# A change to a kernel

A Trainium2 kernel in raw Bass. Each change is traced through the code before it is run; then its result is given, and at the end why.

## The inputs

From the reference program:

~~~python
kernel_name = 'mk_gnn_resnorm_d4_gnn_r16_f038f3'
~~~

The reference program's inputs, by name, type and shape:

~~~text
x: float32 [6250, 32]
src: int32 [200000]
dst: int32 [200000]
edge_attr_32: float32 [200000, 32]
edge_weight: float32 [200000]
L1_gnn_lin0_w: float32 [32, 32]
L1_gnn_lin0_b: float32 [32]
L1_gnn_en1_w: float32 [128, 32]
L1_gnn_en1_b: float32 [128]
L1_gnn_en2_w: float32 [1024, 128]
L1_gnn_en2_b: float32 [1024]
L1_gnn_conv_bias: float32 [32]
L1_gnn_gru_wih: float32 [96, 32]
L1_gnn_gru_whh: float32 [96, 32]
L1_gnn_gru_bih: float32 [96]
L1_gnn_gru_bhh: float32 [96]
L2_gnn_weight: float32 [32, 32]
L2_gnn_bias: float32 [32]
~~~

## The kernel

This version passes the check below. Parts that the changes do not touch are left out, as marked.

~~~python
from contextlib import ExitStack, contextmanager
import concourse.bass as bass
from concourse import mybir
from concourse.alu_op_type import AluOpType as ALU
F32 = mybir.dt.float32
BF16 = mybir.dt.bfloat16
F16 = mybir.dt.float16
I32 = mybir.dt.int32
U32 = mybir.dt.uint32
ACT = mybir.ActivationFunctionType
AX = mybir.AxisListType.X
P = 128
NODES, D, EDGES, K = 6250, 32, 200000, 128
EQ, ET = 125, 1600
NQ, NM = 98, 64
WN = 8
NC = NM // WN
NB, PW = 4, 16
HI, LO = 49, 16
NW = HI * LO
# ... lines 21 to 28 stand in the diff
GATE = 4 * D
META = 5
ROW = META + D
STEPS0, STEPS1, ALPHA, EPS = 3, 6, 0.9, 1e-5
ST, SBODIES = 16, 50
HT, HBODIES = 40, 20
RT = ET // 16
# ... lines 36 to 39 left out
def phase(nc, *names):
    with ExitStack() as ctx:
        sems = [ctx.enter_context(nc.semaphore(n)) for n in names]
        with nc.Block() as block:
            yield (block, *sems)
        nc.gpsimd.dma_reset()
        for s in sems:
            nc.gpsimd.sem_clear(s)
        nc.all_engine_barrier()
class Chain:
    def __init__(self, eng, sem, base=0):
        self.eng, self.sem, self.base, self.n = eng, sem, base, 0
    def __call__(self, ins):
# ... lines 53 to 64 stand in the diff
def hold(eng, sem):
    eng.sem_inc(sem, 1)
class Mem:
    pass
def load_nodes(sp, dst, dram, sem):
    sp.dma_start(dst[0:FULL, :], dram[0:FULL * NM, :].rearrange("(q m) f -> q (m f)", m=NM)).then_inc(sem, 16)
    sp.dma_start(dst[FULL:FULL + 1, 0:REST * D],
                 dram[FULL * NM:NODES, :].rearrange("(q m) f -> q (m f)", q=1)).then_inc(sem, 16)
# ... lines 73 to 75 left out
        def _(sp):
            sp.dma_start(m.src[:, :], src.rearrange("(q t) -> q t", t=ET)).then_inc(edges_in, 16)
            sp.dma_start(m.dst[:, :], dst.rearrange("(q t) -> q t", t=ET)).then_inc(edges_in, 16)
            sp.dma_start(m.wcol[:, :], weight.rearrange("(q t) -> q t", t=ET)).then_inc(edges_in, 16)
            sp.wait_ge(edges_in, 48)
        @block.gpsimd
        def _(pool):
            nc.gpsimd.iota(m.iota_i[:, :], [[1, NW]], base=0, channel_multiplier=0).then_inc(iotas, 1)
            nc.gpsimd.iota(m.pcol_i[:, :], [[1, 1]], base=0, channel_multiplier=1).then_inc(iotas, 1)
# ... lines 85 to 119 left out
def count_windows(nc, m):
    with phase(nc, "hots", "counted", "stored", "filled", "turned", "copied") as (
# ... lines 122 to 136 left out
        def _(pe):
            for k in range(8):
# ... lines 139 to 141 left out
                for j in range(4):
                    c = (k % 4) * 4 + j
                    mm = nc.tensor.transpose(m.ps_g[0:RT, k % 4, j * EQ:(j + 1) * EQ], digit[:, c * RT:(c + 1) * RT],
                                             m.ident[0:EQ, 0:EQ])
                mm.then_inc(turned, 1)
            for g in range(2):
                half = slice(g * P, (g + 1) * P)
                mm = nc.tensor.matmul(m.ps_count[:, half], m.zero_b[0:1, 0:HI], m.zero_b[0:1, 0:P],
                                      start=True, stop=False, skip_group_check=True)
            mm.then_inc(counted, 2)
            with pe.Fori(0, HBODIES) as i:
                for h in range(2):
                    pe.wait_ge(hots, i * 4 + h * 2 + 2)
                    for t in range(HT):
                        g = (h * HT + t) % ST
                        mm = nc.tensor.matmul(m.ps_count[:, g * LO:(g + 1) * LO], m.hot_hi[h][:, t, :],
                                              m.hot_lo[h][:, t, :], start=False, stop=False, skip_group_check=True)
                    mm.then_inc(counted, 1)
            for g in range(2):
                half = slice(g * P, (g + 1) * P)
                mm = nc.tensor.matmul(m.ps_count[:, half], m.zero_b[0:1, 0:HI], m.zero_b[0:1, 0:P],
# ... lines 163 to 165 left out
        def _(act):
            for k in range(8):
                act.wait_ge(turned, k + 1)
                nc.scalar.activation(m.rows_t[:, k, :], m.ps_g[0:RT, k % 4, 0:4 * EQ], ACT.Copy).then_inc(copied, 1)
# ... lines 170 to 184 left out
def place_windows(nc, m):
    with phase(nc, "placed", "scanned", "split_up", "numbered", "kept") as (
            block, placed, scanned, split_up, numbered, kept):
        @block.vector
        def _(dve):
# ... lines 190 to 200 left out
            dve.sem_inc(scanned, 1)
# ... lines 202 to 208 left out
            do(V.tensor_scalar_add(m.first[:, :], m.first[:, :], float(PAD)))
            for c in range(OC):
                do(V.tensor_scalar_add(m.tnum[:, :], m.pcol[:, :], float(OQ * c)))
                do(V.tensor_scalar(b[0:OQ, :], m.first[0:OQ, :], m.tnum[0:OQ, 0:1], None, ALU.is_le))
                do(V.tensor_reduce(m.begun[:, :], b[0:OQ, :], AX, ALU.add))
                do(V.tensor_tensor(m.row_of[:, c:c + 1], m.tnum[0:OQ, :], m.begun[:, :], ALU.subtract))
# ... lines 215 to 220 stand in the diff
                do(V.tensor_tensor(m.starts[:, g * LO:(g + 1) * LO], m.starts[:, (g - 1) * LO:g * LO],
                                   m.count[:, (g - 1) * LO:g * LO], ALU.add))
        @block.sync
        def _(sp):
            sp.wait_ge(scanned, 1)
            sp.dma_start(m.row_dram.unsqueeze(0), m.first_slot[0:1, :]).then_inc(split_up, 16)
# ... lines 227 to 237 stand in the diff
               "scat_a", "scat_b", "win_a", "win_b", "own", "win_ready", "held_sp", "held_pool") as (
            block, row_meta, hots, compared, based, added, taken, started, used, attr_a, attr_b, scat_a, scat_b,
            win_a, win_b, own, win_ready, held_sp, held_pool):
        attr_in, scattered, win_in = (attr_a, attr_b), (scat_a, scat_b), (win_a, win_b)
        @block.sync
        def _(sp):
            for i in peeled(sp, SBODIES):
                for h in range(2):
                    half = i * 2 + h
                    sp.wait_ge(compared, half * ST + ST)
                    hold(sp, held_sp)
                    sp.wait_ge(hots, half * 5 + 5)
                    hold(sp, held_sp)
                    part = bass.ds(half * ST * EQ, ST * EQ)
                    sp.dma_start(m.win_row[h], m.win_rows[part].unsqueeze(0).broadcast_to([EQ, ST * EQ])).then_inc(
                        win_in[h], 16)
                    sp.dma_start(m.whi_row[h], m.whi_rows[part].unsqueeze(0).broadcast_to([HI, ST * EQ])).then_inc(
# ... lines 255 to 257 left out
                    sp.dma_start(m.rows[h][:, :, META:ROW],
                                 attr_v[:, bass.ds(i * 2 * ST + h * ST, ST), :]).then_inc(attr_in[h], 16)
# ... lines 260 to 273 left out
        def _(dve):
# ... lines 275 to 297 left out
            def place(i, half, h):
# ... lines 299 to 329 left out
        def _(pe):
            mm = nc.tensor.matmul
# ... lines 332 to 335 left out
            with pe.Fori(0, SBODIES) as i:
                for h in range(2):
                    half = i * 2 + h
# ... lines 339 to 358 left out
        def _(act):
            with act.Fori(0, SBODIES) as i:
                for h in range(2):
                    act.wait_ge(added, i * 2 + h + 1)
                    nc.scalar.activation(m.start_sb[h], m.ps_start, ACT.Copy).then_inc(started, 1)
def unpack_rows(nc, m):
    slots_v = m.slots.rearrange("(s t) r -> s (t r)", t=TP)
    with phase(nc, "rows_a", "rows_b", "rows_c", "rows_d", "meta_kept", "masked", "degs", "deg_sb",
               "deg_out_a", "deg_out_b", "deg_out_c", "deg_out_d", "held_sp") as (block, *sems):
        rows_in, (meta_kept, masked, degs, deg_sb), deg_out, held_sp = sems[0:4], sems[4:8], sems[8:12], sems[12]
        @block.sync
        def _(sp):
            with sp.Fori(0, BODIES) as i:
                for h in range(L):
                    n = i * L + h
                    sp.wait_ge(meta_kept, n * 2 + 2)
                    hold(sp, held_sp)
                    sp.wait_ge(degs, n + 1)
                    hold(sp, held_sp)
                    sp.dma_start(m.rowin[h], slots_v[:, bass.ds(n * TC * ROW, TC * ROW)]).then_inc(rows_in[h], 16)
        @block.vector
        def _(dve):
            V = nc.vector
            dve.sem_inc(meta_kept, 2 * L)
            with dve.Fori(0, BODIES) as i:
                for h in range(L):
                    n = i * L + h
                    dve.wait_ge(rows_in[h], i * 16 + 16)
                    rows = m.rowin[h].rearrange("s (t r) -> s t r", r=ROW)
# ... lines 388 to 392 left out
                    V.tensor_tensor(m.mask[h], rows[:, :, 1].unsqueeze(2).broadcast_to([P, TC, WN]),
                                    m.node1[:, :].unsqueeze(1).broadcast_to([P, TC, WN]),
                                    ALU.is_equal).then_inc(masked, 1)
        @block.tensor
        def _(pe):
            pe.sem_inc(degs, L)
            with pe.Fori(0, BODIES) as i:
                for h in range(L):
                    n = i * L + h
                    rows = m.rowin[h].rearrange("s (t r) -> s t r", r=ROW)
                    pe.wait_ge(rows_in[h], i * 16 + 16)
                    pe.wait_ge(masked, n + 1)
# ... lines 405 to 410 left out
        def _(act):
            act.sem_inc(deg_sb, 2)
            for i in peeled(act, BODIES):
                for h in range(L):
# ... lines 415 to 417 left out
                    nc.scalar.activation(m.deg_s[h], m.ps_deg[h % 2], ACT.Copy).then_inc(deg_sb, 1)
                    act.wait_ge(deg_sb, n + 3)
                    act.dma_start(m.deg_dram[:, bass.ds(n * TC * WN, TC * WN)], m.deg_s[h]).then_inc(deg_out[h], 16)
# ... lines 421 to 428 stand in the diff
        @block.vector
        def _(dve):
            V = nc.vector
# ... lines 432 to 437 stand in the diff
                V.tensor_scalar(m.into[ch % 2], m.rows_f[0:OQ, :], m.row_of[:, ch:ch + 1], None,
                                ALU.is_equal).then_inc(placed, 1)
            dve.wait_ge(summed, OC)
            for b in range(4):
                V.tensor_copy(m.src_c[:, b * (JT // 4):(b + 1) * (JT // 4)],
                              m.ps_g[:, b, 0:JT // 4]).then_inc(moved, 1)
            dve.wait_ge(moved, 4)
        @block.tensor
        def _(pe):
            def turn_chunk(ch):
                if ch >= 2:
# ... lines 449 to 454 stand in the diff
                    turn_chunk(ch + 1)
                pe.wait_ge(turned_sb, ch + 1)
                pe.wait_ge(placed, ch + 1)
                for b in range(4):
                    mm = nc.tensor.matmul(m.ps_g[:, b, 0:JT // 4], m.src_turned[ch % 2],
                                          m.into[ch % 2][:, b * (JT // 4):(b + 1) * (JT // 4)],
                                          start=(ch == 0), stop=(ch == OC - 1))
                mm.then_inc(summed, 1)
        @block.scalar
        def _(act):
            for ch in range(OC):
                act.wait_ge(turned, ch + 1)
                if ch >= 2:
                    act.wait_ge(summed, ch - 1)
                nc.scalar.activation(m.src_turned[ch % 2], m.ps_s2[ch % 2][0:OQ, 0:P], ACT.Copy).then_inc(turned_sb, 1)
def owner_of(own, c):
    return own.rearrange("t (q c) -> t c q", c=NC)[:, c, :]
def own_tiles(nc, m, dve, own, named, used):
    for ch in range(OC):
        if ch >= 2:
            dve.wait_ge(used, ch - 1)
        nc.vector.tensor_scalar(own[ch % 2], m.iota[0:OQ, :], m.win_of[:, ch:ch + 1], None, ALU.is_equal).then_inc(named, 1)
def node_degrees(nc, m):
    with phase(nc, "deg_in", "named", "summed", "copied", "rooted", "own") as (
            block, deg_in, named, summed, copied, rooted, own):
        @block.sync
        def _(sp):
            for j in range(3):
                sp.dma_start(m.deg_t[:, :, j * WN:(j + 1) * WN],
                             m.deg_dram[j, :].rearrange("(ch t n) -> t ch n", t=OQ, n=WN)).then_inc(deg_in, 16)
        @block.tensor
        def _(pe):
            pe.wait_ge(deg_in, 48)
            for ch in range(OC):
                pe.wait_ge(named, ch + 1)
                for c in range(NC):
                    mm = nc.tensor.matmul(m.ps_degree[:, c * 3 * WN:(c + 1) * 3 * WN], owner_of(m.own_e[ch % 2], c),
                                          m.deg_t[:, ch, :], start=(ch == 0 and c == 0), stop=(ch == OC - 1),
                                          skip_group_check=True)
                mm.then_inc(summed, 1)
        @block.vector
        def _(dve):
# ... lines 497 to 499 left out
            dve.wait_ge(summed, OC)
# ... lines 501 to 508 left out
            dve.sem_inc(copied, 1)
# ... lines 510 to 514 left out
        def _(act):
            act.wait_ge(copied, 1)
            nc.scalar.activation(m.deg_w, m.deg_w, ACT.Sqrt, scale=2.0 ** 30).then_inc(rooted, 1)
            for x in (m.inv_self, m.inv_in, m.inv_out):
                nc.scalar.activation(x, x, ACT.Sqrt).then_inc(rooted, 1)
def rows_of_batch(nc, m, i, h, q):
    first = h * TC + q * TS
    table = bass.at_runtime_partition(m.row_at[0:1, first:first + TS], i)
    _, rows = nc.values_load_multi_w_load_instructions(
# ... lines 524 to 541 stand in the diff
                            f(i, i * L + h - lag, h - lag)
                        elif not is_first(i):
                            f(i - 1, i * L + h - lag, h - lag + L)
            if tail is not None:
                tail()
            for late in range(max(lag for _, lag in steps)):
                for f, lag in steps:
                    if lag > late:
                        h = L + late - lag
# ... lines 551 to 623 stand in the diff
            pe.sem_inc(summed, L)
            pe.sem_inc(folded, L)
# ... lines 626 to 632 stand in the diff
                    s = mm(m.ps_s[:, a, :, :], m.xs[h][:, a * P:(a + 1) * P], m.mask[h][:, 4 * a:4 * a + 4, :],
                           start=True, stop=True)
                s.then_inc(summed, 1)
            def group(matmuls, pair):
                for x in matmuls:
                    d, j = x // 4, x % 4
                    last = mm(m.ps_pj[D * j:D * (j + 1), :], m.en2[:, x, :], m.g[pair][:, x, :, :],
                              start=(d == 0), stop=(d == D // 4 - 1))
                return last
            def outer(i, n, h):
                pe.wait_ge(eh_in[h % 2], i * 32 + h // 2 * 16 + 16)
                for u in range(U):
                    if u % (U // 2) == 0:
                        pe.wait_ge(made, 2 * n + u // (U // 2) + 1 + 2 * L)
                    pe.wait_ge(g_sb, n * U + u + 1)
# ... lines 648 to 651 left out
                    o.then_inc(g_done, 1)
                    if is_first(i) and h < 2:
                        continue
                    if u == U // 2 - 1:
                        if h % 2 == 0:
                            pe.wait_ge(g_sb, n * U + 4)
                            pe.wait_ge(pj_sb, n + 2)
                        first = (h % 2) * D // 2
                        last = group(range(first, first + D // 2), 1 - h // 2)
                        if h % 2 == 1:
                            last.then_inc(grouped, 2)
            def last_group():
                pe.wait_ge(g_sb, BODIES * L * U + 4)
                pe.wait_ge(pj_sb, BODIES * L + 2)
                group(range(D), 1).then_inc(grouped, 2)
            def fold(i, n, h):
                pe.wait_ge(s_sb, n * 4 + 5)
                pe.wait_ge(pj_sb, n - h % 2 + 6)
                pe.wait_ge(out_sb, n + 1)
                mm(m.ps_out, m.pj[h // 2][:, (h % 2) * P:(h % 2 + 1) * P], m.fold, start=True, stop=False)
                mm(m.ps_out, m.s[h], after, start=False, stop=True).then_inc(folded, 1)
            skewed(pe, (fold, 4), (sum_rows, 0), (outer, 0), tail=last_group)
        @block.scalar
        def _(act):
            copy = ACT.Copy
            act.sem_inc(s_sb, 1)
            act.sem_inc(out_sb, 1)
            act.sem_inc(g_sb, 4)
            act.sem_inc(pj_sb, 4)
            def copy_sums(i, n, h):
                act.wait_ge(summed, n + 1 + L)
                act.wait_ge(folded, n + 1)
                for j in range(4):
# ... lines 685 to 696 stand in the diff
                act.wait_ge(grouped, n + 5)
                act.wait_ge(folded, n - 3 + L)
                nc.scalar.activation(m.pj[h // 2], m.ps_pj, copy).then_inc(pj_sb, 2)
            def store(i, n, h):
                act.wait_ge(folded, n + 1 + L)
                wait_after_first(act, stored[h], i * 16)
# ... lines 703 to 709 stand in the diff
    GT, GJ = 16 * TC, 16 * JC
    per = 2 if weight is not None else 1
    with phase(nc, "idx_a", "idx_b", "idx_c", "idx_d", "got_a", "got_b", "got_c", "got_d", "put_a", "put_b", "put_c",
               "put_d", "in_a", "in_b", "in_c", "in_d", "st_a", "st_b", "st_c", "st_d", "masked", "summed", "s_sb",
               "folded", "out_sb", "landed", "held_sp", "held_pool", "attr_a", "attr_b", "eh_a", "eh_b", "unpacked", "turned",
               "turned_sb", "encoded", "biased", "relu") as (block, *sems):
        idx_in, got, put, loaded, stored = (sems[4 * k:4 * k + 4] for k in range(5))
        masked, summed, s_sb, folded, out_sb, landed, held_sp, held_pool = sems[20:28]
        attr_in, eh_out, (unpacked, turned, turned_sb, encoded, biased, relu) = sems[28:30], sems[30:32], sems[32:38]
        slots_v = m.slots.rearrange("(s t) r -> s (t r)", t=TP)
        def skewed(eng, *steps, bodies=BODIES):
# ... lines 721 to 733 left out
        def _(pool):
            for i in peeled(pool, JBODIES):
                for h in range(L):
                    pool.wait_ge(idx_in[h], i * 16 + 16)
                    wait_after_first(pool, put[h], i * 16)
# ... lines 739 to 746 left out
        def _(act):
            def prefetch(i, n, h):
                wait_after_first(act, got[h], i * GJ)
                act.dma_start(m.idx[h], m.src_c[:, bass.ds(n * JC, JC)]).then_inc(idx_in[h], 16)
            def keep(i, n, h):
                act.wait_ge(got[h], i * GJ + GJ)
                act.dma_start(m.xg_dram[:, bass.ds(n * JC * D, JC * D)], m.xg[h]).then_inc(put[h], 16)
                act.wait_ge(put[h], i * 16 + 16)
                act.sem_inc(landed, 1)
            skewed(act, (prefetch, 0), (keep, 2), bodies=JBODIES)
        @block.sync
        def _(sp):
            def fetch(i, n, h):
                for q in range(2):
                    rows = rows_of_batch(nc, m, i, h, q)
# ... lines 762 to 769 left out
            def store(i, n, h):
# ... lines 771 to 792 left out
        def _(dve):
# ... lines 794 to 796 left out
            def meta(n, word):
                return m.meta_t[:, bass.ds(n * TC * 3, TC * 3)].rearrange("s (t r) -> s t r", r=3)[:, :, word]
# ... lines 799 to 806 left out
            def copy_sums(i, n, h):
                dve.wait_ge(summed, n + 1 + L)
                dve.wait_ge(folded, n + 1)
                for j in range(4):
                    rows = slice(D * j, D * (j + 1))
# ... lines 812 to 846 left out
        def _(pe):
            mm = nc.tensor.matmul
# ... lines 849 to 880 left out
def add_tiles(nc, m):
    with phase(nc, "parts_a", "parts_b", "parts_c", "parts_d", "named", "agg") as (block, *sems):
# ... lines 883 to 885 left out
        def _(sp):
            parts = m.part_dram.rearrange("(ch t n) o -> t ch (n o)", t=OQ, n=WN)
            for j in range(4):
                a, b = bounds[j], bounds[j + 1]
                sp.dma_start(m.parts[:, a:b, :], parts[:, a:b, :]).then_inc(parts_in[j], 16)
        @block.vector
        def _(dve):
            own_tiles(nc, m, dve, m.own_p, named, agg)
        @block.tensor
        def _(pe):
            for ch in range(OC):
                if ch in bounds:
                    pe.wait_ge(parts_in[bounds.index(ch)], 16)
                pe.wait_ge(named, ch + 1)
                for c in range(NC):
                    mm = nc.tensor.matmul(m.agg_of[c], owner_of(m.own_p[ch % 2], c), m.parts[:, ch, :],
                                          start=(ch == 0 and c % 2 == 0), stop=(ch == OC - 1),
                                          skip_group_check=True)
                mm.then_inc(agg, 1)
            pe.wait_ge(agg, OC)
def by_node(x, rows=NM):
    return x.unsqueeze(2).broadcast_to([NQ, rows, D])
def by_feature(x, rows=NM):
# ... lines 909 to 912 left out
    V = nc.vector
# ... lines 914 to 934 left out
        def _(dve):
            do = Chain(dve, cleared)
            for t in (m.x, m.en1, m.lin0, m.gru_i, m.gru_h):
                do(nc.vector.memset(t, 0.0))
# ... lines 939 to 946 left out
            def spread(x, rows, times):
                return x.unsqueeze(0).unsqueeze(0).broadcast_to([rows, times, x.shape[0]])
# ... lines 949 to 969 left out
        def _(dve):
            do = Chain(dve, own)
            V = nc.vector
            do(V.tensor_tensor(m.gate_b[:, 0:2 * D], m.bias_i[:, 0:2 * D], m.bias_h[:, 0:2 * D], ALU.add))
            do(V.tensor_copy(m.gate_b[:, 2 * D:3 * D], m.bias_i[:, 2 * D:3 * D]))
            do(V.tensor_copy(m.gate_b[:, 3 * D:GATE], m.bias_h[:, 2 * D:3 * D]))
# ... lines 976 to 979 left out
            def _(dve):
                do = Chain(dve, own)
                do(nc.vector.tensor_tensor(feats(m.y), feats(src), by_node(m.inv_w), ALU.mult))
                dve.sem_inc(ready, 1)
            @block.sync
            def _(sp):
                store_nodes(sp, m, m.y, ready, stored)
# ... lines 987 to 1004 left out
            def _(sp):
                store_nodes(sp, m, m.y, ready, stored)
# ... lines 1007 to 1015 left out
        def _(dve):
            layer_norm(nc, m, Chain(dve, own), to_act, from_act, m.x, m.h)
        @block.scalar
        def _(act):
            root_for_norm(nc, m, act, to_act, from_act)
def turn(nc, m, pe, x, out_i, turned, turned_sb):
    for c in range(NB):
# ... lines 1023 to 1025 left out
        for j in range(4):
            mm = nc.tensor.transpose(m.ps_s2[s % 2][:, j * NQ:(j + 1) * NQ], x[:, (4 * c + j) * P:(4 * c + j + 1) * P],
# ... lines 1028 to 1035 left out
def first_state(nc, m):
    with phase(nc, "turned", "turned_sb", "out_ps", "biased", "ready", "stored") as (
            block, turned, turned_sb, out_ps, biased, ready, stored):
        @block.tensor
        def _(pe):
            turn(nc, m, pe, m.x, 0, turned, turned_sb)
            pe.wait_ge(turned_sb, NB)
            for c in range(NB):
                for j in range(4):
                    mm = nc.tensor.matmul(m.agg[c][:, j * P:(j + 1) * P], m.turned_m[:, 4 * c + j, :], m.lin0,
                                          start=True, stop=True)
            mm.then_inc(out_ps, 1)
        @block.scalar
        def _(act):
            copy_turned(nc, m, act, m.turned_m, 0, turned, turned_sb)
            act.wait_ge(biased, NB)
            nc.scalar.activation(m.h, m.h, ACT.Relu).then_inc(ready, 1)
        @block.vector
        def _(dve):
            dve.wait_ge(out_ps, 1)
            for c in range(NB):
                nc.vector.tensor_tensor(feats(m.h[:, c * PW * D:(c + 1) * PW * D]), feats(m.agg[c]),
                                        by_feature(m.lin0_b, PW), ALU.add).then_inc(biased, 1)
        @block.sync
        def _(sp):
            store_nodes(sp, m, m.h, ready, stored)
# ... lines 1062 to 1112 left out
        def _(sp):
            store_nodes(sp, m, m.h, ready, stored)
# ... lines 1115 to 1124 left out
        def _(dve):
            Chain(dve, own)(nc.vector.tensor_tensor(feats(m.y), feats(m.x), by_node(by), ALU.mult))
            dve.sem_inc(ready, 1)
        @block.sync
        def _(sp):
            store_nodes(sp, m, m.y, ready, stored)
# ... lines 1131 to 1136 left out
        def _(dve):
            V = nc.vector
            do = Chain(dve, own)
            for c in range(NB):
                do(V.tensor_tensor(feats(m.h[:, c * PW * D:(c + 1) * PW * D]), feats(m.agg[c]),
                                   by_node(m.inv_in[:, c * PW:(c + 1) * PW], PW), ALU.mult))
            do(V.tensor_tensor(feats(m.h), feats(m.h), by_feature(m.b2), ALU.add))
            do(V.tensor_scalar_max(m.h, m.h, 0.0))
# ... lines 1145 to 1151 left out
        def _(dve):
            V = nc.vector
            do = Chain(dve, own)
            for c in range(NB):
                part = slice(c * PW * D, (c + 1) * PW * D)
                do(V.tensor_tensor(m.h[:, part], m.agg[c], m.y[:, part], ALU.add))
            do(V.tensor_tensor(feats(m.h), feats(m.h), by_node(m.inv_self), ALU.mult))
    norm_phase(nc, m)
def store_result(nc, m, out):
    with phase(nc, "stored") as (block, stored):
        @block.sync
        def _(sp):
            sp.dma_start(out[0:FULL * NM, :].rearrange("(q m) f -> q (m f)", m=NM),
                         m.x[0:FULL, :]).then_inc(stored, 16)
            sp.dma_start(out[FULL * NM:NODES, :].rearrange("(q m) f -> q (m f)", q=1),
                         m.x[FULL:FULL + 1, 0:REST * D]).then_inc(stored, 16)
            sp.wait_ge(stored, 32)
def build(nc, x, src, dst, attr, weight, w, out):
    m = Mem()
    with ExitStack() as whole:
        def make(stack):
            def sb(name, shape, dt=F32, halves=0):
                if halves:
                    return [stack.enter_context(nc.sbuf_tensor(f"sb_{name}{i}", shape, dt))[:] for i in range(halves)]
                return stack.enter_context(nc.sbuf_tensor(f"sb_{name}", shape, dt))[:]
            return sb
        sb = make(whole)
        dram = lambda name, shape, dt=F32: nc.dram_tensor(name, shape, dt, kind="Internal").ap()
        m.slots = dram("slots", [P * TP, ROW])
        m.eh_dram = dram("eh", [P, TP * K])
        m.node_dram = dram("node_rows", [NQ * NM, D])
        m.part_dram = dram("parts", [TP * WN, D])
# ... lines 1184 to 1190 stand in the diff
        m.ps_g = banks4
        m.agg = [banks4[0:NQ, c, :] for c in range(NB)]
        m.agg_of = [banks4[0:NQ, c // 2, (c % 2) * WN * D:(c % 2 + 1) * WN * D] for c in range(NC)]
        m.ps_pair = [banks4[:, b, :].rearrange("k (t i n) -> k t i n", t=2, n=WN) for b in range(4)]
        m.ps_s = banks_s[:, 0, 0:TC * WN].rearrange("p (a j n) -> p a j n", j=4, n=WN)
# ... lines 1196 to 1198 left out
        m.mask_ps = [banks_p[:, 1, h * TC * WN:(h + 1) * TC * WN].rearrange("p (t n) -> p t n", n=WN) for h in range(L)]
        m.ps_p2 = [banks_p[0:NQ, h, :] for h in range(2)]
        m.ps_count = banks_s[0:HI, 0, 0:ST * LO]
        m.ps_src = banks_s[0:NQ, 1, 0:NM]
        m.ps_base = [banks4[0:EQ, b, 0:ST * LO] for b in range(2)]
        m.ps_start = banks4[0:HI, 2, 0:ST * LO]
# ... lines 1205 to 1213 stand in the diff
        m.deg_w, m.positive, m.inv_w, m.inv_self, m.inv_in, m.inv_out, m.stat = (
            sb(n, [NQ, NM]) for n in ("deg_w", "positive", "inv_w", "inv_self", "inv_in", "inv_out", "stat"))
        with ExitStack() as setup:
            sb = make(setup)
            m.win, m.whi, m.wlo, m.shi, m.slo = (sb(n, [EQ, ET]) for n in ("win", "whi", "wlo", "shi", "slo"))
            m.meta = sb("meta", [EQ, ET * META])
            m.pcol = sb("pcol", [P, 1])
            m.before = sb("before", [P, P])
            m.zero_b = sb("zero_b", [1, P], BF16)
            m.count, m.starts, m.total = sb("count", [HI, ST * LO]), sb("starts", [HI, ST * LO]), sb("total", [HI, LO])
            m.zeros = sb("zeros", [P, OQ * ROW])
            with ExitStack() as stage:
                sb = make(stage)
                m.src, m.dst, m.tmp_i, m.key_i = (sb(n, [EQ, ET], I32) for n in ("src", "dst", "tmp_i", "key_i"))
                m.wcol = sb("wcol", [EQ, ET])
                m.iota_i, m.pcol_i = sb("iota_i", [P, NW], I32), sb("pcol_i", [P, 1], I32)
                prepare_edges(nc, m, src, dst, weight)
            with ExitStack() as stage:
                sb = make(stage)
# ... lines 1233 to 1239 stand in the diff
                count_windows(nc, m)
                place_windows(nc, m)
            with ExitStack() as stage:
                sb = make(stage)
                m.start_sb = sb("start_sb", [HI, ST * LO], halves=2)
# ... lines 1245 to 1248 left out
                m.ahead, m.win_now = sb("ahead", [EQ, ST], halves=2), sb("win_now", [EQ, ST], halves=2)
# ... lines 1250 to 1252 left out
                m.rows = sb("rows", [EQ, ST, ROW], halves=2)
# ... lines 1254 to 1259 left out
        sb = make(whole)
        m.src_c, m.meta_t = sb("src_c", [P, JT], U32), sb("meta_t", [P, TP * 3])
        m.mask = sb("mask", [P, TC, WN], halves=L)
        eh = sb("eh_sb", [P, 2, TC * K])
        m.eh = [eh[:, h] for h in range(2)]
# ... lines 1265 to 1269 left out
        m.gru_i, m.gru_h = sb("gru_i", [P, 4 * GATE]), sb("gru_h", [P, 4 * GATE])
        m.bias_i, m.bias_h, m.gate_b = (sb(n, [NQ, k]) for n, k in (("bias_i", 96), ("bias_h", 96), ("gate_b", GATE)))
        load_everything(nc, m, x, w)
        with ExitStack() as encode:
# ... lines 1274 to 1279 stand in the diff
            m.deg_t = sb("deg_t", [OQ, OC, 3 * WN])
            m.own_e = sb("own_e", [OQ, NW], halves=2)
            unpack_rows(nc, m)
            close_up_sources(nc, m)
# ... lines 1284 to 1291 stand in the diff
        m.parts = g[0:OQ, 0].rearrange("p i t n -> p (i t n)")[:, 0:OC * WN * D].rearrange("p (ch x) -> p ch x", ch=OC)
        m.gates = g[0:NQ, 1].rearrange("p i t n -> p (i t n)")
        m.s_diag = sb("s", [P, TC // 4, 4, WN], halves=L)
        m.s = [x.rearrange("p a j n -> p (a j n)") for x in m.s_diag]
        m.part = sb("part", [P, D], halves=L)
        m.pj = sb("pj", [P, 2 * P], halves=2)
        spread = spread.rearrange("p h t i n -> p (h t i n)")
# ... lines 1299 to 1305 left out
            def _(dve):
                do = Chain(dve, own)
                for x in m.s:
                    do(nc.vector.memset(x, 0.0))
# ... lines 1310 to 1314 left out
def kernel(x, src, dst, edge_attr_32, edge_weight, L1_gnn_lin0_w, L1_gnn_lin0_b, L1_gnn_en1_w, L1_gnn_en1_b,
# ... lines 1316 to 1322 left out
    def put(name, a):
        arrays[name] = np.ascontiguousarray(a)
        return nc.dram_tensor(name, arrays[name].shape, mybir.dt.from_np(arrays[name].dtype), kind="ExternalInput").ap()
# ... lines 1326 to 1339 left out
~~~

## The check

Each version is built for the chip and then run in the instruction-level simulator with its race detector on. The run must end, and the outputs must be finite and agree with the reference within bounds. A version can fail by a data race, a semaphore race, a deadlock, NaN or inf, wrong values, a read of memory that it has not written, or a refusal by the build. The simulator fills memory that was never written with NaN and refuses most reads of bytes that still belong to an earlier tile.

## Change 1, to the kernel above

~~~diff
--- before.py
+++ after.py
@@ -21,8 +21,10 @@
 TC, L, BODIES = 16, 4, 38
 TP = L * TC * BODIES
 TS = TC // 2
-JC, JBODIES, JL = 8, 49, 32
+JC, JBODIES = 8, 49
 JT = L * JC * JBODIES
+RING = 64
+AT = TS + 1
 EC, BATCHES = 8, L * BODIES
 OQ, OC = 128, 19
 PAD = TP - (EDGES - 1) // P - NW
@@ -53,12 +55,15 @@
         self.n += 1
         ins.then_inc(self.sem, 1)
         self.eng.wait_ge(self.sem, self.base + self.n)
-def peeled(eng, count, ahead=1):
+def peeled(eng, count, ahead=1, behind=0):
     yield from range(ahead)
-    with eng.Fori(ahead, count) as i:
+    with eng.Fori(ahead, count - behind) as i:
         yield i
+    yield from range(count - behind, count)
 def is_first(i):
     return isinstance(i, int) and i == 0
+def is_last(i, count):
+    return isinstance(i, int) and i == count - 1
 def wait_after_first(eng, sem, value):
     if not is_first(value):
         eng.wait_ge(sem, value)
@@ -215,6 +220,8 @@
                 do(V.tensor_scalar(m.win_of[:, c:c + 1], m.begun[:, :], -1.0, float(NW), ALU.mult, ALU.add))
             do(V.tensor_scalar(m.row_of[:, :], m.row_of[:, :], float(1 - PAD), 0.0, ALU.add, ALU.max))
             do(V.tensor_copy(m.row_of_i[:, :], m.row_of[:, :]))
+            do(V.tensor_scalar(m.ring_of_i[:, :], m.row_of_i[:, :], RING - 1, 5, ALU.bitwise_and, ALU.logical_shift_left))
+            do(V.tensor_scalar(m.block_of_i[:, :], m.row_of_i[:, :], 3, 0xff, ALU.logical_shift_right, ALU.bitwise_and))
             dve.sem_inc(numbered, 1)
             dve.wait_ge(split_up, 32)
             for g in range(1, ST):
@@ -227,11 +234,16 @@
             sp.wait_ge(split_up, 16)
             sp.dma_start(m.starts[:, 0:LO], m.row_dram.rearrange("(h l) -> h l", l=LO)).then_inc(split_up, 16)
             sp.wait_ge(numbered, 1)
-            sp.dma_start(m.row_of_dram.rearrange("(ch t) -> t ch", t=OQ), m.row_of_i[:, :],
+            for kept_in, numbers in ((m.row_of_dram, m.row_of_i), (m.ring_of_dram, m.ring_of_i), (m.block_of_dram, m.block_of_i)):
+                sp.dma_start(kept_in.rearrange("(ch t) -> t ch", t=OQ), numbers[:, :],
+                             allow_slow_non_contiguous=True).then_inc(kept, 16)
+            sp.wait_ge(kept, 48)
+            sp.dma_start(m.row_at[:, :], m.row_of_dram.rearrange("(i k) -> i k", k=L * TC)).then_inc(kept, 16)
+            halves = m.ring_at.rearrange("i (g a) -> i g a", a=AT)
+            sp.dma_start(halves[:, :, 0:TS], m.ring_of_dram.rearrange("(i g e) -> i g e", g=2 * L, e=TS)).then_inc(kept, 16)
+            sp.dma_start(halves[:, :, TS:AT], m.block_of_dram.rearrange("(i g e) -> i g e", g=2 * L, e=TS)[:, :, TS - 1:TS],
                          allow_slow_non_contiguous=True).then_inc(kept, 16)
-            sp.wait_ge(kept, 16)
-            sp.dma_start(m.row_at[:, :], m.row_of_dram.rearrange("(i k) -> i k", k=L * TC)).then_inc(kept, 16)
-            sp.wait_ge(kept, 32)
+            sp.wait_ge(kept, 96)
 def scatter_rows(nc, m, attr):
     attr_v = attr.rearrange("(q t) f -> q t f", t=ET)
     with phase(nc, "row_meta", "hots", "compared", "based", "added", "taken", "started", "used", "attr_a", "attr_b",
@@ -421,8 +433,16 @@
             for h in range(L):
                 act.wait_ge(deg_out[h], BODIES * 16)
 def close_up_sources(nc, m):
-    with phase(nc, "numbers", "counted", "turned", "turned_sb", "placed", "summed", "moved") as (
-            block, numbers, counted, turned, turned_sb, placed, summed, moved):
+    with phase(nc, "numbers", "counted", "turned", "turned_sb", "placed", "summed", "moved", "reached", "totalled",
+               "rounded", "kept") as (
+            block, numbers, counted, turned, turned_sb, placed, summed, moved, reached, totalled, rounded, kept):
+        @block.sync
+        def _(sp):
+            sp.wait_ge(rounded, 3)
+            sp.dma_start(m.need_dram.unsqueeze(0), m.need_i[:, :]).then_inc(kept, 16)
+            sp.wait_ge(kept, 16)
+            sp.dma_start(m.need_at[:, :], m.need_dram.rearrange("(i k) -> i k", k=L)).then_inc(kept, 16)
+            sp.wait_ge(kept, 32)
         @block.gpsimd
         def _(pool):
             nc.gpsimd.iota(m.rows_i[:, :], [[1, JT]], base=0, channel_multiplier=0).then_inc(numbers, 1)
@@ -432,6 +452,15 @@
             dve.wait_ge(numbers, 1)
             V.tensor_copy(m.rows_f[:, :], m.rows_i[:, :]).then_inc(counted, 1)
             dve.wait_ge(counted, 1)
+            ends = m.rows_f.rearrange("p (b e) -> p b e", e=JC)[0:OQ, :, JC - 1]
+            V.memset(m.ones[:, :], 1.0).then_inc(reached, 1)
+            for ch in range(OC):
+                V.tensor_scalar(m.reached[:, ch, :], ends, m.row_of[:, ch:ch + 1], None, ALU.is_ge).then_inc(reached, 1)
+            dve.wait_ge(totalled, 1)
+            do = Chain(dve, rounded)
+            do(V.tensor_scalar_add(m.need_f[:, :], m.ps_need, -1.0))
+            do(V.tensor_copy(m.need_i[:, :], m.need_f[:, :]))
+            do(V.tensor_scalar(m.need_i[:, :], m.need_i[:, :], 3, 0xffff, ALU.logical_shift_right, ALU.bitwise_and))
             for ch in range(OC):
                 if ch >= 2:
                     dve.wait_ge(summed, ch - 1)
@@ -449,6 +478,10 @@
                     pe.wait_ge(turned_sb, ch - 1)
                 nc.tensor.transpose(m.ps_s2[ch % 2][0:OQ, 0:P], m.src_t[:, ch * OQ:(ch + 1) * OQ],
                                     m.ident[:, :]).then_inc(turned, 1)
+            pe.wait_ge(reached, OC + 1)
+            for ch in range(OC):
+                mm = nc.tensor.matmul(m.ps_need, m.ones[:, :], m.reached[:, ch, :], start=(ch == 0), stop=(ch == OC - 1))
+            mm.then_inc(totalled, 1)
             turn_chunk(0)
             for ch in range(OC):
                 if ch + 1 < OC:
@@ -524,18 +557,46 @@
         table, engines=[mybir.EngineType.SP], min_val=0, max_val=JT - 1,
         skip_runtime_bounds_check_because="place_windows keeps every number between 0 and JT - 1")
     return rows
+def ring_rows(nc, m, engine, i, h, q):
+    first = (2 * h + q) * AT
+    table = bass.at_runtime_partition(m.ring_at[0:1, first:first + AT], i)
+    _, places = nc.values_load_multi_w_load_instructions(
+        table, engines=[engine], min_val=0, max_val=(RING - 1) * D,
+        skip_runtime_bounds_check_because="place_windows keeps every place within the ring and every block below JT // JC")
+    return places
+def gather_rows(nc, m, pool, got, room, held):
+    for b in range(JT // JC):
+        if b >= RING // JC:
+            pool.wait_ge(room, b - RING // JC + 1)
+            hold(pool, held)
+        for t in range(JC):
+            row = b * JC + t
+            nc.gpsimd.indirect_dma_start(
+                m.xg_ring[:, row % RING * D:(row % RING + 1) * D], None, m.node_dram,
+                bass.IndirectOffsetOnAxis(ap=m.src_c[:, row:row + 1], axis=0)).then_inc(got[b % L], 16)
+def count_blocks(nc, m, sp, got, landed, copied, room):
+    for i in peeled(sp, JBODIES):
+        if not is_first(i):
+            table = bass.at_runtime_partition(m.need_at[0:1, 0:L], i - 1)
+            _, need = nc.values_load_multi_w_load_instructions(
+                table, engines=[mybir.EngineType.SP], min_val=0, max_val=2 * L * BODIES - 1,
+                skip_runtime_bounds_check_because="close_up_sources keeps every number between 0 and that of the last half batch")
+        for j in range(L):
+            sp.wait_ge(got[j], i * 16 * JC + 16 * JC)
+            sp.sem_inc(landed, 1)
+            if not is_first(i):
+                sp.wait_ge(copied, (need[j] & 511) + 1)
+                sp.sem_inc(room, 1)
 def conv_pass(nc, m, after):
-    GT, U = 16 * TC, TC // 2
-    sizes = [JL] * 47 + [16, 16, 16, 8, 8]
-    starts = [sum(sizes[:b]) for b in range(len(sizes))]
-    lane = lambda counts, b: 16 * sum(counts[b % 2:b + 1:2])
-    with phase(nc, "got_a", "got_b", "put_a", "put_b", "in_a", "in_b", "in_c", "in_d", "eh_a", "eh_b",
-               "st_a", "st_b", "st_c", "st_d", "landed", "masked", "twinned", "made", "summed", "g_done", "g_sb",
-               "s_sb", "grouped", "pj_sb", "folded", "out_sb", "held_sp") as (block, *sems):
-        got, put, loaded, eh_in, stored = sems[0:2], sems[2:4], sems[4:8], sems[8:10], sems[10:14]
-        (landed, masked, twinned, made, summed, g_done, g_sb, s_sb, grouped, pj_sb, folded, out_sb, held_sp) = sems[14:27]
-        def skewed(eng, *steps, tail=None):
-            for i in peeled(eng, BODIES, ahead=2):
+    U = TC // 2
+    with phase(nc, "got_a", "got_b", "got_c", "got_d", "eh_a", "eh_b", "st_a", "st_b", "st_c", "st_d", "landed", "room",
+               "copied", "masked", "twinned", "made", "summed", "g_done", "g_sb", "s_sb", "grouped", "pj_sb", "folded",
+               "out_sb", "held_dve", "held_pool") as (block, *sems):
+        got, eh_in, stored = sems[0:4], sems[4:6], sems[6:10]
+        (landed, room, copied, masked, twinned, made, summed, g_done, g_sb, s_sb, grouped, pj_sb, folded, out_sb,
+         held_dve, held_pool) = sems[10:26]
+        def skewed(eng, *steps, tail=None, behind=0):
+            for i in peeled(eng, BODIES, ahead=2, behind=behind):
                 for h in range(L):
                     for f, lag in steps:
                         if h >= lag:
@@ -551,73 +612,46 @@
                         f(BODIES - 1, (BODIES - 1) * L + h, h)
         @block.gpsimd
         def _(pool):
-            def keep(b):
-                pool.wait_ge(got[b % 2], lane(sizes, b))
-                row = starts[b]
-                pool.dma_start(m.xg_dram[:, row * D:(row + sizes[b]) * D], m.xg_two[b % 2][:, 0:sizes[b] * D]).then_inc(
-                    put[b % 2], 16)
-            def count(b):
-                pool.wait_ge(put[b % 2], b // 2 * 16 + 16)
-                pool.sem_inc(landed, sizes[b] // 8)
-            for b in range(len(sizes)):
-                for t in range(sizes[b]):
-                    row = starts[b] + t
-                    nc.gpsimd.indirect_dma_start(
-                        m.xg_two[b % 2][:, t * D:(t + 1) * D], None, m.node_dram,
-                        bass.IndirectOffsetOnAxis(ap=m.src_c[:, row:row + 1], axis=0)).then_inc(got[b % 2], 16)
-                    if b > 0 and t == 2:
-                        keep(b - 1)
-                    if b > 0 and t == 6:
-                        count(b - 1)
-            keep(len(sizes) - 1)
-            count(len(sizes) - 1)
-        @block.sync
-        def _(sp):
-            def fetch(i, n, h):
-                for q in range(2):
-                    rows = rows_of_batch(nc, m, i, h, q)
-                    if q == 0:
-                        sp.wait_ge(summed, n + 1)
-                        sp.wait_ge(made, 2 * n + 2)
-                        hold(sp, held_sp)
-                    sp.wait_ge(landed, ((rows[TS - 1] >> 3) & 255) + 1)
-                    hold(sp, held_sp)
-                    for t in range(TS):
-                        sp.dma_start(m.xs[h][:, (q * TS + t) * D:(q * TS + t + 1) * D],
-                                     m.xg_dram[:, bass.ds(rows[t] * D, D)]).then_inc(loaded[h], 16)
-            def fetch_eh(i, n, h):
-                sp.wait_ge(g_done, (n - 1 + L) * U)
-                hold(sp, held_sp)
-                sp.dma_start(m.eh[h % 2], m.eh_dram[:, bass.ds(n * TC * K, TC * K)]).then_inc(eh_in[h % 2], 16)
-            skewed(sp, (fetch, 0), (fetch_eh, 1))
+            gather_rows(nc, m, pool, got, room, held_pool)
+        @block.sync
+        def _(sp):
+            count_blocks(nc, m, sp, got, landed, copied, room)
         @block.vector
         def _(dve):
             V = nc.vector
             dve.sem_inc(made, 2 * L)
             def meta(n, word):
                 return m.meta_t[:, bass.ds(n * TC * 3, TC * 3)].rearrange("s (t r) -> s t r", r=3)[:, :, word]
-            with dve.Fori(0, BODIES) as i:
-                for h in range(L):
-                    n = i * L + h
-                    dve.wait_ge(summed, n + 1)
-                    dve.wait_ge(made, 2 * n + 2)
-                    V.tensor_tensor(m.mask[h], meta(n, 0).unsqueeze(2).broadcast_to([P, TC, WN]),
-                                    m.node1[:, :].unsqueeze(1).broadcast_to([P, TC, WN]),
-                                    ALU.is_equal).then_inc(masked, 1)
-                    V.tensor_tensor(m.mask_ps[h], meta(n, 0).unsqueeze(2).broadcast_to([P, TC, WN]),
-                                    m.node1[:, :].unsqueeze(1).broadcast_to([P, TC, WN]),
-                                    ALU.is_equal).then_inc(twinned, 1)
+            def prepare(i, n, h):
+                dve.wait_ge(summed, n + 1)
+                dve.wait_ge(made, 2 * n + 2)
+                V.tensor_tensor(m.mask[h], meta(n, 0).unsqueeze(2).broadcast_to([P, TC, WN]),
+                                m.node1[:, :].unsqueeze(1).broadcast_to([P, TC, WN]),
+                                ALU.is_equal).then_inc(masked, 1)
+                V.tensor_tensor(m.mask_ps[h], meta(n, 0).unsqueeze(2).broadcast_to([P, TC, WN]),
+                                m.node1[:, :].unsqueeze(1).broadcast_to([P, TC, WN]),
+                                ALU.is_equal).then_inc(twinned, 1)
+                for q in range(2):
+                    places = ring_rows(nc, m, mybir.EngineType.DVE, i, h, q)
+                    dve.wait_ge(landed, (places[TS] & 255) + 1)
+                    hold(dve, held_dve)
+                    for t in range(TS):
+                        c = V.tensor_copy(m.xs[h][:, (q * TS + t) * D:(q * TS + t + 1) * D], m.xg_ring[:, bass.ds(places[t], D)])
+                    c.then_inc(copied, 1)
+            def spread_half(q):
+                def spread(i, n, h):
+                    tiles = slice(q * TS, (q + 1) * TS)
                     dve.wait_ge(twinned, n + 1)
-                    dve.wait_ge(loaded[h], i * GT + GT)
-                    for q in range(2):
-                        tiles = slice(q * TS, (q + 1) * TS)
-                        dve.wait_ge(g_done, (n - 1 + L) * U + (q + 1) * U // 2)
-                        V.tensor_tensor(
-                            m.spread[q],
-                            m.xs[h].rearrange("s (t i) -> s t i", i=D)[:, tiles, :].unsqueeze(3)
-                            .broadcast_to([P, TS, D, WN]),
-                            m.mask_ps[h][:, tiles, :].unsqueeze(2).broadcast_to([P, TS, D, WN]),
-                            ALU.mult).then_inc(made, 1)
+                    dve.wait_ge(copied, 2 * n + q + 1)
+                    dve.wait_ge(g_done, (n - 1 + L) * U + (q + 1) * U // 2)
+                    V.tensor_tensor(
+                        m.spread[q],
+                        m.xs[h].rearrange("s (t i) -> s t i", i=D)[:, tiles, :].unsqueeze(3)
+                        .broadcast_to([P, TS, D, WN]),
+                        m.mask_ps[h][:, tiles, :].unsqueeze(2).broadcast_to([P, TS, D, WN]),
+                        ALU.mult).then_inc(made, 1)
+                return spread
+            skewed(dve, (spread_half(0), 1), (prepare, 0), (spread_half(1), 1))
         @block.tensor
         def _(pe):
             mm = nc.tensor.matmul
@@ -626,7 +660,7 @@
             pe.sem_inc(grouped, 4)
             pe.sem_inc(g_done, L * U)
             def sum_rows(i, n, h):
-                pe.wait_ge(loaded[h], i * GT + GT)
+                pe.wait_ge(copied, 2 * n + 2)
                 pe.wait_ge(masked, n + 1)
                 pe.wait_ge(s_sb, n * 4 + 1)
                 for a in range(TC // 4):
@@ -685,12 +719,17 @@
                     rows = slice(D * j, D * (j + 1))
                     nc.scalar.activation(m.s_diag[h][rows, :, j, :],
                                          m.ps_s[rows, :, j, :], copy).then_inc(s_sb, 1)
+            def fetch_eh(n, h):
+                act.dma_start(m.eh[h % 2], m.eh_dram[:, bass.ds(n * TC * K, TC * K)]).then_inc(eh_in[h % 2], 16)
             def copy_outer(i, n, h):
                 for u in range(U):
                     act.wait_ge(g_done, (n + L) * U + u + 1)
                     t = (h % 2) * TC + 2 * u
                     nc.scalar.activation(m.g[h // 2][:, :, t:t + 2, :],
                                          m.ps_pair[u % 4].rearrange("k t i n -> k i t n"), copy).then_inc(g_sb, 1)
+                if not (is_last(i, BODIES) and h >= L - 2):
+                    act.wait_ge(g_done, (n + L) * U + U)
+                    fetch_eh(n + 2, h)
             def copy_groups(i, n, h):
                 if h % 2 == 0:
                     return
@@ -703,7 +742,9 @@
                 nc.scalar.activation(m.part[h], m.ps_out, copy).then_inc(out_sb, 1)
                 act.wait_ge(out_sb, n + 2)
                 act.dma_start(m.part_dram[bass.ds(n * TC * WN, TC * WN), :], m.part[h]).then_inc(stored[h], 16)
-            skewed(act, (store, 4), (copy_sums, 0), (copy_outer, 0), (copy_groups, 2))
+            for h in range(2):
+                fetch_eh(h, h)
+            skewed(act, (store, 4), (copy_sums, 0), (copy_outer, 0), (copy_groups, 2), behind=1)
             for h in range(L):
                 act.wait_ge(stored[h], BODIES * 16)
 def plain_pass(nc, m, weight, after, encode=None):
@@ -1184,7 +1225,9 @@
         m.deg_dram = dram("degree_parts", [3, TP * WN])
         m.row_dram = dram("window_counts", [NW])
         m.win_rows, m.whi_rows = dram("window_rows", [ET * EQ], F16), dram("window_digits", [ET * EQ], F16)
-        m.row_of_dram = dram("row_numbers", [TP], I32)
+        m.row_of_dram, m.ring_of_dram, m.block_of_dram = (
+            dram(n, [TP], I32) for n in ("row_numbers", "ring_places", "row_blocks"))
+        m.need_dram = dram("tiles_needed", [JT // JC], I32)
         m.xg_dram = dram("gathered_rows", [P, JT * D])
         psum = lambda name, n: whole.enter_context(nc.psum_tensor(name, [P, n, 512], F32))[:]
         banks4, banks_s, banks_p = psum("banks4", 4), psum("banks_s", 2), psum("banks_p", 2)
@@ -1205,9 +1248,11 @@
         m.ps_turn = banks_p[:, 0, 0:EC * D]
         m.ps_deg = [banks4[0:3, b, 0:TC * WN] for b in range(2)]
         m.ps_eh = [banks4[:, 2 * b:2 * b + 2, :] for b in range(2)]
+        m.ps_need = banks_p[0:1, 0, 0:JT // JC]
         m.ps_degree = banks4[0:NQ, 1, 0:NC * 3 * WN]
         m.iota, m.win_of = sb("iota", [P, NW]), sb("win_of", [OQ, OC])
         m.row_of, m.row_at = sb("row_of", [OQ, OC]), sb("row_at", [BODIES, L * TC], I32)
+        m.ring_at, m.need_at = sb("ring_at", [BODIES, 2 * L * AT], I32), sb("need_at", [JBODIES, L], I32)
         m.ident = sb("ident", [P, P])
         m.node1, m.fold = sb("node1", [P, WN]), sb("fold", [P, D])
         m.deg_out = sb("deg_out", [NQ, NM])
@@ -1233,7 +1278,8 @@
                 m.cnt, m.tiles, m.scan0, m.scan1, m.first, m.first_slot = (
                     sb(n, [P, NW]) for n in ("cnt", "tiles", "scan0", "scan1", "first", "first_slot"))
                 m.cnt_i = sb("cnt_i", [P, NW], I32)
-                m.tnum, m.begun, m.row_of_i = sb("tnum", [P, 1]), sb("begun", [OQ, 1]), sb("row_of_i", [OQ, OC], I32)
+                m.tnum, m.begun = sb("tnum", [P, 1]), sb("begun", [OQ, 1])
+                m.row_of_i, m.ring_of_i, m.block_of_i = (sb(n, [OQ, OC], I32) for n in ("row_of_i", "ring_of_i", "block_of_i"))
                 m.hot_hi = sb("hot_hi", [EQ, HT, HI], BF16, halves=2)
                 m.hot_lo = sb("hot_lo", [EQ, HT, LO], BF16, halves=2)
                 m.rows_t = sb("rows_t", [RT, 8, 4 * EQ], F16)
@@ -1274,6 +1320,8 @@
             sb = make(encode)
             m.src_t = sb("src_t", [P, TP])
             m.rows_i, m.rows_f = sb("rows_i", [P, JT], I32), sb("rows_f", [P, JT])
+            m.ones, m.reached = sb("ones", [OQ, 1]), sb("reached", [OQ, OC, JT // JC])
+            m.need_f, m.need_i = sb("need_f", [1, JT // JC]), sb("need_i", [1, JT // JC], I32)
             m.into, m.src_turned = sb("into", [OQ, JT], halves=2), sb("src_turned", [OQ, P], halves=2)
             m.rowin = sb("rowin", [P, TC * ROW], halves=L)
             m.deg_s = sb("deg_s", [3, TC * WN], halves=L)
@@ -1284,8 +1332,9 @@
             node_degrees(nc, m)
         sb = make(whole)
         m.idx = sb("idx", [P, JC], U32, halves=L)
-        xg = sb("xg", [P, 2 * JL * D])
-        m.xg, m.xg_two = ([xg[:, h * n:(h + 1) * n] for h in range(k)] for k, n in ((L, JC * D), (2, JL * D)))
+        xg = sb("xg", [P, RING * D])
+        m.xg_ring = xg
+        m.xg = [xg[:, h * JC * D:(h + 1) * JC * D] for h in range(L)]
         m.xs = sb("xs", [P, TC * D], halves=L)
         spread, g = sb("spread", [P, 2, TS, D, WN]), sb("g", [P, 2, D, 2 * TC, WN])
         m.spread, m.g = [spread[:, h] for h in range(2)], [g[:, h] for h in range(2)]
~~~

### Trace

1. The diff, in order.
 - Constants: JL goes; RING=64 and AT=9 come.
 - `peeled` gains `behind`, and `is_last` is added.
 - `place_windows` adds ring_of_i and block_of_i, their DRAM copies, `ring_at`, and a `kept` total of 96.
 - `close_up_sources` adds a sync block, ones/reached/need_f/need_i, `ps_need` in banks_p bank 0, and four semaphores.
 - Helpers: `ring_rows`, `gather_rows`, `count_blocks`.
 - `conv_pass`: got goes from two to four semaphores, put and loaded go, and room and copied come. Pool only gathers, sync only counts, and Vector copies ring rows into xs. `sum_rows` waits on copied, and ACT issues `fetch_eh`.
 - Buffers: `xg` becomes [P, RING*D]; need_at and need_dram are new.

2. Place numbers. `row & 63`, shifted left by 5, is at most 63*32 = 2016, which is (RING-1)*D. The last tile, 2431, has row 2431-784+1-86 = 1562, with PAD = 2432-1562-784 = 86. Its block is 1562>>3 = 195, and there are JT//JC = 196 blocks. Masks 255 and 511 lose nothing, since half batches end at 303.

3. `kept`: three stores give 48, which is waited. Then row_at, the places and the block column give 48 more, and 96 is waited. `ring_at` row i holds 8 groups of 9, filled at 0:8 and at 8:9, with 2*L*AT = 72 columns. Every column has a writer before use.

4. `need`: `reached` is 1 where 8b+7 >= row. The 19 matmuls add these into [1,196] fp32, 784 bytes, one bank, `start` on ch 0. The count minus one is the last tile with a row in block b or earlier, and the shift by 3 gives its half batch. Row 0 belongs to the early tiles, so the count is at least 1. `reached` gets 1 memset and 19 compares = 20 = OC+1, matching PE's wait. Vector then waits `totalled`, which PE raises before `turn_chunk(0)`, so no circle forms. `rounded` reaches 3 through Chain, as sync expects. need_at [49,4] is filled from 196 numbers.

5. Does the ring wait on itself? Pool for block b>=8 waits `room >= b-7`. Sync raises room number k while handling block k+3, so block 8 needs room 1, raised at block 4, after the got wait of block 4. Raising it needs `copied` past need[0], whose half batch spans at most 8 rows and so reaches at most block 1, already landed. Middle trip, block 100: room 93 comes at block 96 and needs the last reader of block 92, which touches at most block 93. Last, block 195: room 188 comes at block 191. No deadlock here.

6. Is a ring slot overwritten while Vector reads it? Block 8 uses the slot of block 0, and room 1 follows `copied >= need[0]+1`. The increment sits on the eighth copy of each half; the Trainium skill's TensorE page gives VectorE a strict FIFO queue, so the earlier reads precede it. This closes through `copied` and `room`.

7. Semaphore got. The increments: `.then_inc(got[b % L], 16)`, eight DMAs per block, 128 per block. The wait: `sp.wait_ge(got[j], i * 16 * JC + 16 * JC)`. Trip i=0, j=0 waits got[0] >= 128 for block 0. Which DMAs may already have raised got[0]? Pool's guard is `if b >= RING // JC`, with RING//JC = 8. Blocks 0 to 7 are issued with no wait at all. Block 4 has 4 % 4 = 0 and raises got[0] too, while rows of block 0 may be in flight. So 256 increments are in flight on got[0] against a wait for 128. Blocks 5, 6 and 7 do the same on got[1], got[2] and got[3].

8. Does the queue order close it? All sixteen DMAs come from Pool. The DMA page of the Trainium skill says the sixteen engines finish independently, that each posts its own +1, and that two DMAs in flight sharing one semaphore can satisfy the earlier threshold before the earlier data landed. A fast engine's increments from block 4 can stand in for a slow engine's missing ones from block 0. Sync would then raise `landed` to 1, and Vector would copy ring slots not fully written. Nothing between blocks 0 and 4 on Pool waits.

9. Is the steady state the same? For b=8, room 1 comes after sync met got[0] >= 256 for block 4, so block 8 adds to got[0] only once block 4 is counted. For b=12, room 5 is raised at block 8, after its wait for 384. The shared use is therefore separated from block 8 on, and the exposure is the first lap only, blocks 0 to 3 against 4 to 7. The removed code met `got[b % 2]` in `keep(b-1)` during block b, before block b+1 reused that semaphore; that separation went with it. `plain_pass` keeps `wait_after_first(pool, put[h], i * 16)` for its four.

10. xs and masks. `prepare(n)` waits `summed >= n+1` and `made >= 2n+2`, which with presets 4 and 8 mean batch n-4 is consumed by PE and by both spreads. `sum_rows` waits `copied >= 2n+2`; `spread` waits 2n+q+1. The order spread0(n-1), prepare(n), spread1(n-1) needs only g_done of earlier batches and landed blocks, so PE's outer(n-1) gets its second half after prepare(n). This is acyclic.

11. eh loads. Batches 0 and 1 are issued first. `fetch_eh(n+2, h)` follows `g_done >= (n+L)*U+U`, all of outer(n), and outer(n) itself waited eh_in, so no two loads share an eh_in semaphore in flight. Body 37 is peeled by `behind=1`, and h=2,3 skip; the last load is batch 151. Each eh_in gets 76 loads, 1216, equal to the last wait 37*32+16+16.

12. Space: xg is 64*32 elements, unchanged. The encode stage grows by about 16.5 KiB (`reached` 14896 bytes, need about 1.5 KiB); the total cannot be formed from the printed lines. The definition of ps_s2 is left out; nothing is rested on it.

13. Weighing. Arithmetic, banks and the handshakes close. What stays open is the reuse of got by blocks 4 to 7 before blocks 0 to 3 are waited for: a wait that increments of two blocks can meet. It arises at the start of the first convolution pass, ahead of any value comparison. The forecast is a semaphore race on got, with the residual chance that same-queue completions are taken as ordered.

Verdict before the run: it fails with a semaphore race (chance of passing: 27 in 100).

### Result

The version failed with a semaphore race.

~~~text
SemaphoreRace: Pool (I-12463) increments semaphore 160:got_a from 128 to 144 and is not ordered after SP (I-17448)'s wait for it >= 128, which can be met by Pool (I-12367) (incremented it to 16), Pool (I-12370) (incremented it to 32), Pool (I-12373) (incremented it to 48), Pool (I-12376) (incremented it to 64), Pool (I-12379) (incremented it to 80), Pool (I-12382) (incremented it to 96), Pool (I-12385) (incremented it to 112), Pool (I-12388) (incremented it to 128) and also by Pool (I-12370) (incremented it to 32), Pool (I-12373) (incremented it to 48), Pool (I-12376) (incremented it to 64), Pool (I-12379) (incremented it to 80), Pool (I-12382) (incremented it to 96), Pool (I-12385) (incremented it to 112), Pool (I-12388) (incremented it to 128) and this update: on hardware the wait may pass after either.
~~~

## Trying a fix

Step 7 found it. Pool I-12367 to I-12388 are the eight increments of block 0; the one from 128 to 144 is the first of block 4. A repair must order blocks 4 to 7 after the 128 counts of blocks 0 to 3 on `got[b % L]`; a Pool wait suffices.

~~~diff
--- before.py
+++ after.py
@@ -569,4 +569,7 @@
         if b >= RING // JC:
             pool.wait_ge(room, b - RING // JC + 1)
+            hold(pool, held)
+        elif b >= L:
+            pool.wait_ge(got[b % L], 16 * JC)
             hold(pool, held)
         for t in range(JC):
~~~

Each added wait needs only the 128 increments of a block already issued, so it adds no circle. Block 4 now adds to `got[0]` after every increment that the sync wait counts, and from block 8 on `room` gives the order. No buffer or semaphore is added. The remaining risk is a hidden fault: only the eighth Vector copy raises `copied`. Passing is the likelier outcome. Chance of passing: 72 in 100.

The patched version passed the check.

The pass confirms the cause. The patch cures the fault: `pool.wait_ge(got[b % L], 16 * JC)` keeps each of blocks 4 to 7 from being issued until all 128 increments of the block four earlier have arrived. It gives up the first-lap overlap between those two blocks; from block 8 `room` works as before. The try says that a repair must order blocks 4 to 7 after the 128 counts, which is too strict: ordering them after the sync wait would also do, and so would giving blocks 4 to 7 semaphores of their own. The patched version was not run on a chip.

## Why change 1 failed

The wait for 128 is safe only if an increment it does not count is ordered after the wait or after the increments it counts. The Trainium skill's DMA page gives the reason: the engines finish independently, so a later DMA on the same semaphore can fill an earlier one's count. Before the change, the wait in `keep(b - 1)` gave that order. A chip would be exposed too: Vector could copy ring rows not yet written.

The trace in hindsight. The forecast was right. Step 7 decided it, with step 8 on engine completions; step 9 correctly confined it to blocks 0 to 3 against 4 to 7. One figure is false: step 12 says the encode stage "grows by about 16.5 KiB". `reached` takes 14896 bytes, `need_f` and `need_i` 1568, and `ones` 4, which is 16468 bytes or 16.1 KiB. The patched version, which differs only in the gather guard, was built and passed, which settles the space sum left open there. The residual doubt in step 13, that same-queue completions might count as ordered, is settled by the message.

To carry over. When DMAs rotate over a few semaphores while their buffer is a deeper ring, check that each semaphore's previous wait, or the increments it counts, is ordered before its next increment, above all in the first lap where the ring guard is skipped.
